# A change to a kernel

A Trainium2 kernel in raw Bass. Each change is traced through the code before it is run; then its result is given, and at the end why.

## The inputs

From the reference program:

~~~python
kernel_name = 'mk_gnn_preln_d2_gnn_r8_8e4a7e'
_drawn_inputs = setup_inputs
def setup_inputs(seed: int=0):
    np.random.seed(seed)
    _w = jnp.asarray
    def _rec_inputs():
        import jax
        import jax.numpy as jnp
        _gk = jax.random.key(seed)
        x = -0.0002117 + 1 * jax.random.normal(jax.random.fold_in(_gk, 1), (3125, 1024), jnp.float32)
        src = jax.random.randint(jax.random.fold_in(_gk, 2), (50000,), 0, 3125, jnp.int32)
        dst = jax.random.randint(jax.random.fold_in(_gk, 3), (50000,), 0, 3125, jnp.int32)
        _o = jnp.argsort(dst, stable=True)
        src = src[_o]
        dst = dst[_o]
        return (x, src, dst)
    x, src, dst = _rec_inputs()
    def _L0_gnn_setup():
        import jax, jax.numpy as jnp
        import numpy as np
        N = 3125
        E = 50000
        H = 4
        C = 256
        D_IN = 1024
        NEG_SLOPE = 0.2
        key = jax.random.key(seed)
        k1, k2, k3, k4, k5, k6 = jax.random.split(key, 6)
        x = jax.random.normal(k1, (N, D_IN), dtype=jnp.float32)
        edge_index = jax.random.randint(k2, (2, E), 0, N, dtype=jnp.int64)
        scale = 1.0 / np.sqrt(D_IN)
        W = jax.random.normal(k3, (D_IN, H * C), dtype=jnp.float32) * scale
        att_src = jax.random.normal(k4, (H, C), dtype=jnp.float32) * 0.1
        att_dst = jax.random.normal(k5, (H, C), dtype=jnp.float32) * 0.1
        bias = jax.random.normal(k6, (H * C,), dtype=jnp.float32) * 0.01
        return {'x': x, 'edge_index': edge_index, 'W': W, 'att_src': att_src, 'att_dst': att_dst, 'bias': bias}
    _L0_gnn_all = _L0_gnn_setup()
    _L0_gnn_in = {k: v for k, v in _L0_gnn_all.items() if k in ('W', 'att_src', 'att_dst', 'bias')}
    del _L0_gnn_all
    def _L1_gnn_setup():
        import jax, jax.numpy as jnp
        import numpy as np
        NEG_SLOPE = 0.1
        EPS = 1e-05
        key = jax.random.key(seed)
        k1, k2, k3, k4, k5 = jax.random.split(key, 5)
        N, E, DIN, DOUT = (1250, 20000, 1024, 1024)
        x = jax.random.normal(k1, (N, DIN), dtype=jnp.float32)
        W = jax.random.normal(k2, (DIN, DOUT), dtype=jnp.float32) * 0.02
        a = jax.random.normal(k3, (1, 2 * DOUT), dtype=jnp.float32) * 0.02
        src = jax.random.randint(k4, (E,), 0, N, dtype=jnp.int64)
        dst = jax.random.randint(k5, (E,), 0, N, dtype=jnp.int64)
        return {'x': x, 'W': W, 'a': a, 'src': src, 'dst': dst}
    _L1_gnn_all = _L1_gnn_setup()
    _L1_gnn_in = {k: v for k, v in _L1_gnn_all.items() if k in ('W', 'a')}
    del _L1_gnn_all
    return {'x': x, 'src': src, 'dst': dst, 'L0_gnn_W': _L0_gnn_in['W'], 'L0_gnn_att_src': _L0_gnn_in['att_src'], 'L0_gnn_att_dst': _L0_gnn_in['att_dst'], 'L0_gnn_bias': _L0_gnn_in['bias'], 'L1_gnn_W': _L1_gnn_in['W'], 'L1_gnn_a': _L1_gnn_in['a']}
def setup_inputs(seed=0):
    import zlib
    import numpy as np
    out = dict(_drawn_inputs(seed))
    spreads = {}
    factors = {'L0_gnn_bias': 7.729, 'L1_gnn_a': 4.539}
    for name, (base, spread) in spreads.items():
        noise = np.random.default_rng([zlib.crc32(name.encode()), seed]).standard_normal(out[name].shape)
        drawn = base * np.exp(spread * noise) if base else spread * noise
        out[name] = jnp.asarray(drawn.astype(out[name].dtype))
    for name, factor in factors.items():
        out[name] = (out[name] * factor).astype(out[name].dtype)
    return out
~~~

## The kernel

This version passes the check below. Parts that the changes do not touch are left out, as marked.

~~~python
from contextlib import ExitStack
import concourse.bass as bass
from concourse import mybir
F32 = mybir.dt.float32
F32R = mybir.dt.float32r
BF16 = mybir.dt.bfloat16
F16 = mybir.dt.float16
U32 = mybir.dt.uint32
I32 = mybir.dt.int32
ALU = mybir.AluOpType
ACT = mybir.ActivationFunctionType
AX_X = mybir.AxisListType.X
P = 128
N = 3125
D = 1024
H = 4
C = D // H
E = 50000
SLOPE0 = 0.2
SLOPE1 = 0.1
LN_EPS = 1e-5
SUM_EPS = 1e-5
NEG = -1.0e30
TILES = -(-N // P)
NP = TILES * P
TAIL = N - (TILES - 1) * P
KC = D // P
HALF = 512
CX = C + 1
GT = 5
G = TILES // GT
GW = GT * P
EP = 125
ER = E // EP
# ... lines 35 to 42 stand in the diff
def hold(eng, passed, sem, value):
    eng.wait_ge(sem, value)
    eng.sem_inc(passed, 1)
def build(nc, x, src, dst, w0, att_src, att_dst, bias, w1, a1, out):
    counts = nc.dram_tensor("counts", [NP * NP, 1], F32, kind="Internal").ap()
    table = nc.dram_tensor("edge_table", [NP * NP, 1], F32, kind="Internal").ap()
    table2 = table.rearrange("(d s) o -> d (s o)", s=NP)
    arow_d = nc.dram_tensor("a_src_rows", [H * TILES, P], F32, kind="Internal").ap()
    trow_d = nc.dram_tensor("dst_term_rows", [G * 2 * H * GT, P], F32, kind="Internal").ap()
    agg_d = nc.dram_tensor("attention_sums", [H, NP, CX], F32, kind="Internal").ap()
    x1_d = nc.dram_tensor("x1", [NP, D], F32, kind="Internal").ap()
    alrow_d = nc.dram_tensor("al_rows", [TILES, P], F32, kind="Internal").ap()
    low_d = nc.dram_tensor("h2_low", [NP, D], F32R, kind="Internal").ap()
    ctx = ExitStack()
    with ctx:
        ident = ctx.enter_context(nc.sbuf_tensor("ident", [P, P], F32))
        crowded = ctx.enter_context(nc.sbuf_tensor("crowded", [P, 1], I32))
        with ExitStack() as both:
            xp = both.enter_context(nc.sbuf_tensor("xp", [P, TILES, H, CX], F32))
            a_src = both.enter_context(nc.sbuf_tensor("a_src", [P, TILES * H], F32))
            a_dst = both.enter_context(nc.sbuf_tensor("a_dst", [P, TILES * H], F32))
            with ExitStack() as edges:
                key = edges.enter_context(nc.sbuf_tensor("key", [P, EX], F32))
                phase1(nc, x, src, dst, w0, att_src, att_dst, table, table2, arow_d,
                       ident, xp, a_src, a_dst, key, crowded)
                any_edges(nc, table, counts, ident, key, crowded)
            phase2(nc, table2, arow_d, trow_d, agg_d, ident, xp, a_src, a_dst)
        with ExitStack() as both:
            h2 = both.enter_context(nc.sbuf_tensor("h2", [P, TILES * D], F32R))
            al = both.enter_context(nc.sbuf_tensor("al", [P, TILES], F32))
            ar = both.enter_context(nc.sbuf_tensor("ar", [P, TILES], F32))
            phase3(nc, x, bias, w1, a1, agg_d, x1_d, alrow_d, low_d, ident, h2, al, ar)
            phase4(nc, table2, alrow_d, x1_d, low_d, ident, h2, ar, out)
def phase1(nc, x, src, dst, w0, att_src, att_dst, table, table2, arow_d,
           ident, xp, a_src, a_dst, key, crowded):
    ctx = ExitStack()
    with ctx:
        def sb(name, shape, dt=F32):
            return ctx.enter_context(nc.sbuf_tensor(name, shape, dt))
        def sem(name):
            return ctx.enter_context(nc.semaphore(name))
        w_sb = sb("w0_sb", [P, KC, D])
        att_bc = sb("att_bc", [P, 2, D])
        xt = [sb(f"xt{k}", [P, D]) for k in range(2)]
        ht = [sb(f"ht{k}", [P, D]) for k in range(2)]
        hT = [sb(f"hT{k}", [P, KC, P]) for k in range(2)]
        stats = sb("stats", [P, 2, 6])
        mv = sb("mv", [P, 2])
        std = sb("std", [P, 1])
        rstd = sb("rstd", [P, 1])
        nbias = sb("nbias", [P, 1])
        prod = sb("prod", [P, C])
        asd = [sb(f"asd{k}", [P, 2, H]) for k in range(2)]
        a_hm = sb("a_hm", [P, H * TILES])
        a_rows = sb("a_rows", [H * TILES, P])
        neg = sb("neg", [P, 1, GW])
        e_src = sb("e_src", [P, EX], I32)
        e_dst = sb("e_dst", [P, EX], I32)
        equal = [sb(f"equal{k}", [P, HALO + ER], BF16) for k in range(2)]
        later = sb("later", [P, ER], BF16)
        before = sb("before", [P, ER], BF16)
        back = sb("back", [P, 2, ER])
        bad = sb("bad", [P, 1])
        bad_all = sb("bad_all", [P, 1])
        lnc = sb("lnc", [P, ER])
        skip = sb("skip", [P, ER])
        idx = sb("idx", [P, ER], U32)
        idx_st = [sb(f"idx_st{k}", [P, EB], U32) for k in range(2)]
        lnc_st = [sb(f"lnc_st{k}", [P, EB]) for k in range(2)]
        eps = sb("eps", [P, 1])
        tp = ctx.enter_context(nc.psum_tensor("tp", [P, KC * P], F32))
        mm = [ctx.enter_context(nc.psum_tensor(f"mm{k}", [P, D], F32)) for k in range(2)]
        edges_in = sem("edges_in")
        weights_in = sem("weights_in")
        x_in = [sem(f"x_in{k}") for k in range(2)]
        neg_set = sem("neg_set")
        ones_set = sem("ones_set")
        table_clear = sem("table_clear")
        consts = sem("consts")
        stats_done = sem("stats_done")
        aggr_done = sem("aggr_done")
        std_done = sem("std_done")
        rstd_done = sem("rstd_done")
        norm_done = sem("norm_done")
        h_done = sem("h_done")
        h_used = sem("h_used")
        hT_done = sem("hT_done")
        mm_done = sem("mm_done")
        xp_copied = sem("xp_copied")
        scored = sem("scored")
        scores_kept = sem("scores_kept")
        a_hm_done = sem("a_hm_done")
        a_T_done = sem("a_T_done")
        a_rows_done = sem("a_rows_done")
        a_rows_out = sem("a_rows_out")
        pads_set = sem("pads_set")
        key_done = sem("key_done")
        compared = sem("compared")
        tallied = sem("tallied")
        edge_math = sem("edge_math")
        bad_set = sem("bad_set")
        bad_done = sem("bad_done")
        bad_summed = sem("bad_summed")
        ln_in = sem("ln_in")
        ln_done = sem("ln_done")
        idx_done = sem("idx_done")
        staged = sem("staged")
        lnc_out = [sem(f"lnc_out{k}") for k in range(2)]
        passed = sem("passed_phase1")
        block = ctx.enter_context(nc.Block())
        @block.sync
        def _(sp):
            sp.sem_inc(h_done, 2)
            sp.wait_ge(pads_set, 2)
            for e_sb, e_in in ((e_dst, dst), (e_src, src)):
                near = e_in.rearrange("(p t) -> p t", t=ER)
                sp.dma_start(e_sb[0:EP, HALO:HALO + ER], near).then_inc(edges_in, 16)
                sp.dma_start(e_sb[1:EP, 0:HALO], near[0:EP - 1, ER - HALO:ER]).then_inc(edges_in, 16)
                sp.dma_start(e_sb[0:EP - 1, HALO + ER:EX], near[1:EP, 0:HALO]).then_inc(edges_in, 16)
# ... lines 162 to 167 stand in the diff
            for k, att in enumerate((att_src, att_dst)):
                sp.dma_start(att_bc[:, k, :],
                             att.rearrange("h c -> (h c)").rearrange("(o n) -> o n", o=1).to_broadcast([P, D]))\
                    .then_inc(weights_in, 16)
            with sp.Fori(1, TILES // 2) as r:
                i = r * 2
                for k in range(2):
                    load(i + k, k)
            load(TILES - 1, 0, TAIL)
            sp.wait_ge(a_rows_done, 1)
            sp.dma_start(arow_d, a_rows[:, :]).then_inc(a_rows_out, 16)
            sp.wait_ge(a_rows_out, 16)
        @block.gpsimd
        def _(pool):
            pool.memset(neg[:, :, :], NEG).then_inc(neg_set, 1)
            pool.memset(ident[:, :], 0.0).then_inc(consts, 1)
            pool.wait_ge(consts, 1)
            pool.affine_select(out=ident[:, :], in_=ident[:, :], compare_op=ALU.not_equal, fill=1.0,
                               base=0, pattern=[[-1, P]], channel_multiplier=1).then_inc(consts, 1)
            pool.wait_ge(bad_done, 1)
            pool.partition_all_reduce(bad_all[:, :], bad[:, :], P, bass.bass_isa.ReduceOp.add)\
                .then_inc(bad_summed, 1)
            pool.wait_ge(table_clear, 16 * TILES)
            pool.wait_ge(idx_done, 1)
            pool.wait_ge(ln_done, 2)
            def write_counts(b, k):
                cols = bass.ds(b * EB, EB)
                pool.tensor_copy(idx_st[k][:, :], idx[:, cols]).then_inc(staged, 1)
                pool.tensor_copy(lnc_st[k][:, :], lnc[:, cols]).then_inc(staged, 1)
                hold(pool, passed, staged, 2 * b + 2)
                for j in range(EB):
                    pool.indirect_dma_start(
                        out=table, out_offset=bass.IndirectOffsetOnAxis(ap=idx_st[k][:, j:j + 1], axis=0),
                        in_=lnc_st[k][:, j:j + 1], in_offset=None,
                        bounds_check=NP * NP - 1, oob_is_err=False).then_inc(lnc_out[k], 16)
            blocks = ER // EB
            for k in range(2):
                write_counts(k, k)
            with pool.Fori(1, blocks // 2) as r:
                b = r * 2
                for k in range(2):
                    hold(pool, passed, lnc_out[k], b * (8 * EB))
                    write_counts(b + k, k)
            for k in range(2):
                pool.wait_ge(lnc_out[k], ER * 8)
        @block.scalar
        def _(act):
            def normalise(i, k):
                act.wait_ge(aggr_done, i + 1)
                act.activation(std[:, :], mv[:, 1:2], ACT.Sqrt, bias=eps[:, :]).then_inc(std_done, 1)
                act.wait_ge(norm_done, i + 1)
                act.wait_ge(h_used, i + 1)
                act.activation(ht[k][:, :], xt[k][:, :], ACT.Relu, bias=nbias[:, :], scale=rstd[:, :])\
                    .then_inc(h_done, 1)
            def keep_transposed(i, k):
                act.wait_ge(h_used, i + 3)
                act.wait_ge(mm_done, i + 1)
                act.activation(hT[k][:, :, :].rearrange("p k n -> p (k n)"), tp[:, :], ACT.Copy)\
                    .then_inc(hT_done, 1)
            def keep_xp(i, k):
# ... lines 228 to 251 stand in the diff
                    keep_transposed(i + k + 1, 1 - k)
                    normalise(i + k + 2, k)
                    keep_xp(i + k, k)
            keep_transposed(TILES - 2, 1)
            normalise(TILES - 1, 0)
            keep_xp(TILES - 3, 0)
            keep_transposed(TILES - 1, 0)
            keep_xp(TILES - 2, 1)
            keep_xp(TILES - 1, 0)
            act.wait_ge(a_T_done, 1)
            act.activation(a_rows[:, :], tp[0:H * TILES, 0:P], ACT.Copy).then_inc(a_rows_done, 1)
        @block.vector
        def _(dve):
            dve.memset(e_dst[:, :], -1).then_inc(pads_set, 1)
            dve.memset(e_src[:, :], -1).then_inc(pads_set, 1)
            dve.memset(later[:, :], 0.0).then_inc(tallied, 1)
            dve.memset(before[:, :], 0.0).then_inc(tallied, 1)
            dve.memset(xp[:, :, :, C:CX], 1.0).then_inc(ones_set, 1)
            dve.memset(eps[:, :], LN_EPS).then_inc(ones_set, 1)
            def statistics(i, k, rounds):
                dve.wait_ge(x_in[k], rounds * 16)
                for j in range(2):
                    dve.bn_stats(stats[:, j, :], xt[k][:, j * HALF:(j + 1) * HALF]).then_inc(stats_done, 1)
                hold(dve, passed, stats_done, 2 * i + 2)
                dve.bn_aggr(mv[:, :], stats[:, :, :].rearrange("p a b -> p (a b)")).then_inc(aggr_done, 1)
                dve.wait_ge(std_done, i + 1)
                dve.reciprocal(rstd[:, :], std[:, :]).then_inc(rstd_done, 1)
                dve.wait_ge(rstd_done, i + 1)
                dve.scalar_tensor_tensor(out=nbias[:, :], in0=mv[:, 0:1], scalar=-1.0, in1=rstd[:, :],
                                         op0=ALU.mult, op1=ALU.mult).then_inc(norm_done, 1)
                dve.wait_ge(h_done, i + 3)
            def score(i, k):
                dve.wait_ge(mm_done, i + 3)
                for h in range(H):
                    for j in range(2):
                        dve.tensor_tensor_reduce(out=prod[:, :], in0=mm[k][:, h * C:(h + 1) * C],
                                                 in1=att_bc[:, j, h * C:(h + 1) * C], scale=1.0, scalar=0.0,
                                                 op0=ALU.mult, op1=ALU.add, accum_out=asd[k][:, j, h:h + 1])\
                            .then_inc(scored, 1)
                        dve.wait_ge(scored, i * (2 * H) + 2 * h + j + 1)
                dve.tensor_copy(a_src[:, bass.ds(i * H, H)], asd[k][:, 0, :]).then_inc(scores_kept, 1)
                dve.tensor_copy(a_dst[:, bass.ds(i * H, H)], asd[k][:, 1, :]).then_inc(scores_kept, 1)
            mine = slice(HALO, HALO + ER)
            def compare(k, slot):
                dve.tensor_tensor(equal[slot][:, :], key[:, 0:HALO + ER], key[:, bass.ds(k, HALO + ER)],
                                  ALU.is_equal).then_inc(compared, 1)
            def tally(k, slot):
                dve.wait_ge(compared, k)
                dve.wait_ge(tallied, k * 2)
                dve.tensor_tensor(later[:, :], later[:, :], equal[slot][:, mine], ALU.add).then_inc(tallied, 1)
                dve.tensor_tensor(before[:, :], before[:, :], equal[slot][:, bass.ds(k * -1 + HALO, ER)],
                                  ALU.add).then_inc(tallied, 1)
            def two_comparisons(r):
                k = r * 2 + 1
                for j in range(2):
                    dve.wait_ge(tallied, (k + j) * 2)
                    compare(k + j + 1, 1 - j)
                    tally(k + j, j)
            def index_edges():
                dve.tensor_tensor(back[:, 0, :], e_dst[:, mine], e_dst[:, HALO - 1:HALO + ER - 1],
                                  ALU.subtract).then_inc(edge_math, 1)
                dve.tensor_tensor(back[:, 1, :], e_dst[:, mine], e_dst[:, 0:ER],
                                  ALU.subtract).then_inc(edge_math, 1)
                dve.wait_ge(edge_math, 2)
                dve.tensor_scalar(back[:, 0, :], back[:, 0, :], 0.0, None, ALU.is_lt).then_inc(edge_math, 1)
                dve.tensor_scalar(back[:, 1, :], back[:, 1, :], 1.0, None, ALU.is_lt).then_inc(edge_math, 1)
                dve.wait_ge(edge_math, 4)
                dve.tensor_reduce(bad[0:EP, :], back[0:EP, :, :].rearrange("p a b -> p (a b)"), AX_X, ALU.max)\
                    .then_inc(bad_done, 1)
                dve.wait_ge(bad_done, 1)
                dve.wait_ge(tallied, 2 * HALO)
                dve.tensor_scalar(lnc[:, :], later[:, :], 1.0, None, ALU.add).then_inc(ln_in, 1)
                dve.tensor_scalar(back[:, 0, :], key[:, mine], 0.0, None, ALU.is_lt).then_inc(edge_math, 1)
                dve.wait_ge(edge_math, 5)
                dve.tensor_tensor(back[:, 0, :], back[:, 0, :], before[:, :], ALU.add).then_inc(edge_math, 1)
                dve.wait_ge(bad_summed, 1)
                dve.wait_ge(edge_math, 6)
                dve.tensor_scalar(back[:, 0, :], back[:, 0, :], bad_all[:, :], None, ALU.add)\
                    .then_inc(edge_math, 1)
                dve.tensor_copy(crowded[:, :], bad_all[:, :]).then_inc(edge_math, 1)
                dve.wait_ge(edge_math, 8)
                dve.tensor_scalar(skip[:, :], back[:, 0, :], 0.0, OOB, ALU.is_gt, ALU.mult)\
                    .then_inc(edge_math, 1)
                dve.wait_ge(edge_math, 9)
                dve.tensor_tensor(idx[:, :], skip[:, :], key[:, mine], ALU.add).then_inc(idx_done, 1)
                dve.wait_ge(ln_done, 1)
                dve.scalar_tensor_tensor(out=lnc[:, :], in0=later[:, :], scalar=0.5, in1=lnc[:, :],
                                         op0=ALU.is_gt, op1=ALU.mult).then_inc(ln_done, 1)
            dve.memset(bad[:, :], 0.0).then_inc(bad_set, 1)
            dve.wait_ge(bad_set, 1)
            dve.wait_ge(edges_in, 96)
            dve.scalar_tensor_tensor(out=key[:, :], in0=e_dst[:, :], scalar=float(NP), in1=e_src[:, :],
# ... lines 344 to 356 stand in the diff
                    statistics(r * 2 + k + 2, k, r + 2)
                    score(r * 2 + k, k)
            statistics(TILES - 1, 0, TILES // 2 + 1)
            score(TILES - 3, 0)
            score(TILES - 2, 1)
            score(TILES - 1, 0)
            dve.wait_ge(scores_kept, 2 * TILES)
            dve.tensor_copy(a_hm[:, :].rearrange("p (h t) -> p h t", h=H),
                            a_src[:, :].rearrange("p (t h) -> p h t", h=H)).then_inc(a_hm_done, 1)
        @block.tensor
        def _(pe):
            def transpose_h(i, k):
                pe.wait_ge(h_done, i + 3)
                pe.wait_ge(hT_done, i)
                for c in range(KC):
                    last = pe.transpose(tp[:, c * P:(c + 1) * P], ht[k][:, c * P:(c + 1) * P], ident[:, :])
                last.then_inc(h_used, 1)
            def project(i, k):
                pe.wait_ge(hT_done, i + 1)
                pe.wait_ge(xp_copied, i + 1)
                for c in range(KC):
                    for f in range(2):
                        last = pe.matmul(mm[k][:, f * HALF:(f + 1) * HALF], hT[k][:, c, :],
                                         w_sb[:, c, f * HALF:(f + 1) * HALF], start=c == 0, stop=c == KC - 1)
                last.then_inc(mm_done, 1)
            pe.sem_inc(xp_copied, 2)
            pe.wait_ge(consts, 2)
            pe.wait_ge(weights_in, 48)
            transpose_h(0, 0)
            with pe.Fori(0, TILES // 2) as r:
                i = r * 2
                for k in range(2):
                    transpose_h(i + k + 1, 1 - k)
                    project(i + k, k)
            project(TILES - 1, 0)
            pe.wait_ge(a_hm_done, 1)
            pe.wait_ge(hT_done, TILES)
            pe.transpose(tp[0:H * TILES, 0:P], a_hm[:, :], ident[:, :]).then_inc(a_T_done, 1)
def any_edges(nc, table, counts, ident, key, crowded):
    with ExitStack() as ctx:
        flag = nc.values_load(crowded[0:1, 0:1], min_val=0, max_val=P)
        ctx.enter_context(nc.If(flag > 0))
        ctx.enter_context(ExitStack())
        def sb(name, shape, dt=F32):
            return ctx.enter_context(nc.sbuf_tensor(name, shape, dt))
        def sem(name):
            return ctx.enter_context(nc.semaphore(name))
        zeros = sb("zeros", [P, NP])
        below = sb("below", [P, P])
        col = sb("col", [P, 1])
        spread = sb("spread", [P, P])
        same = sb("same", [P, P])
        same_low = sb("same_low", [P, P])
        times = sb("times", [P, 1])
        first = sb("first", [P, 1])
        skip1 = sb("skip1", [P, 1])
        idx1 = sb("idx1", [P, 1], U32)
        seen = sb("seen", [P, 1])
        ln_seen = sb("ln_seen", [P, 1])
        turned = ctx.enter_context(nc.psum_tensor("turned", [P, P], F32))
        set_up = sem("set_up")
        zeroed = sem("zeroed")
        col_math = sem("col_math")
        turned_done = sem("turned_done")
        idx_ready = sem("idx_ready")
        seen_clear = sem("seen_clear")
        seen_in = sem("seen_in")
        seen_done = sem("seen_done")
        ln_seen_done = sem("ln_seen_done")
        written = sem("written")
        col_written = sem("col_written")
        passed = sem("passed_any_edges")
        block = ctx.enter_context(nc.Block())
        @block.sync
        def _(sp):
            sp.wait_ge(set_up, 1)
            with sp.Fori(0, TILES) as i:
                sp.dma_start(rows(counts.rearrange("(d s) o -> d (s o)", s=NP), i), zeros[:, :])\
                    .then_inc(zeroed, 16)
        @block.gpsimd
        def _(pool):
# ... lines 438 to 444 left out
            with pool.Fori(0, ER) as c:
# ... lines 446 to 459 left out
        def _(act):
            with act.Fori(0, ER) as c:
                act.wait_ge(seen_done, c + 1)
                act.activation(ln_seen[:, :], seen[:, :], ACT.Ln).then_inc(ln_seen_done, 1)
        @block.tensor
        def _(pe):
            with pe.Fori(0, ER) as c:
# ... lines 467 to 469 left out
        def _(dve):
            dve.wait_ge(set_up, 3)
            with dve.Fori(0, ER) as c:
# ... lines 473 to 475 left out
                step(1, dve.tensor_copy(col[:, :], key[:, bass.ds(c + HALO, 1)]))
                step(2, dve.tensor_copy(spread[:, :], col[:, :].to_broadcast([P, P])))
# ... lines 478 to 489 left out
def phase2(nc, table2, arow_d, trow_d, agg_d, ident, xp, a_src, a_dst):
# ... lines 491 to 502 left out
    assert VS >= H and CW <= GW and CH * CW == NP and ITEMS % 2 == 0 and STEPS % VS == 0 and COPY < STEPS - 1
# ... lines 504 to 509 left out
    with ctx:
        def sb(name, shape, dt=F32):
            return ctx.enter_context(nc.sbuf_tensor(name, shape, dt))
        def sem(name):
            return ctx.enter_context(nc.semaphore(name))
# ... lines 515 to 517 left out
        L = sb("L", [P, TILES, GW])
        t12 = [sb(f"t12_{k}", [P, 2, GW]) for k in range(2)]
        v = [sb(f"v{k}", [P, GW]) for k in range(VS)]
# ... lines 521 to 563 left out
        def _(sp):
            def load_item(g, item, first=False):
                c, dt = divmod(item, GT)
                if dt == 0 and first:
                    if c >= 2:
                        hold(sp, passed, maxed, (item - GT) * H + H)
                    for h in range(H):
                        sp.dma_start(a_src_chunk(c, h, first),
                                     arow_v[h:h + 1, c * CW:(c + 1) * CW].to_broadcast([P, CW])).then_inc(bc2_in[c % 2], 16)
                elif dt == 0:
                    hold(sp, passed, maxed, (g * ITEMS + item) * H + H)
                    sp.dma_start(bc[:, :, :], arow_v[:, c * CW:(c + 1) * CW].rearrange("(o h) c -> o h c", o=1)
                                 .to_broadcast([P, H, CW])).then_inc(bc_in, 16)
                hold(sp, passed, maxed, (g * ITEMS + item) * H)
                sp.dma_start(nat[item % 2][:, :], table2[bass.ds(g * GW + dt * P, P), c * CW:(c + 1) * CW])\
                    .then_inc(nat_in[item % 2], 16)
            def store_sums(g, h):
                unit = g * H + h
                hold(sp, passed, acc_free, unit * GT + 2 * GT)
                sp.dma_start(agg_d[h, bass.ds(g * GW, GW), :].rearrange("(t p) c -> p t c", p=P),
                             stage[:, :, :]).then_inc(agg_out, 16)
            def load_terms(g, h, first=False):
# ... lines 586 to 588 left out
                sp.dma_start(t12[h % 2][:, :, :],
                               rows_g.rearrange("(k h t) p -> h k (t p)", k=2, h=H)[h:h + 1, :, :]
                               .to_broadcast([P, 2, GW])).then_inc(t12_in[h % 2], 16)
# ... lines 592 to 616 left out
            with sp.Fori(1, G - 1) as g:
                group(g, True)
            group(G - 1, False)
            store_sums(G - 1, H - 1)
            sp.wait_ge(agg_out, 16 * G * H + 16)
        @block.gpsimd
        def _(pool):
            def load_block(g, s):
                hold(pool, passed, L_turned, g * TILES + max(s + 1, 2))
                pool.dma_start(blk[s % 2][:, :, :],
                               table2[bass.ds(g * GW, GW), s * P:(s + 1) * P].rearrange("(t p) c -> p t c", p=P))\
                    .then_inc(blk_in[s % 2], 16)
            pool.sem_inc(L_turned, 2)
            with pool.Fori(0, G) as g:
# ... lines 631 to 633 left out
        def _(act):
# ... lines 635 to 639 left out
            def fill(g, s):
                act.wait_ge(L_turned, g * TILES + s + 3)
                act.activation(L[:, s, :], lt[:, 0:GW], ACT.Copy).then_inc(L_filled, 1)
# ... lines 643 to 661 left out
            with act.Fori(0, G - 1) as g:
                group(g, True)
            group(G - 1, False)
        @block.tensor
        def _(pe):
# ... lines 667 to 700 left out
            with pe.Fori(0, G - 1) as g:
                group(g, True)
            group(G - 1, False)
        @block.vector
        def _(dve):
# ... lines 706 to 795 left out
            with dve.Fori(1, G - 1) as g:
                group(g, True)
            group(G - 1, False)
            keep_sums(G - 1, H - 1)
def phase3(nc, x, bias, w1, a1, agg_d, x1_d, alrow_d, low_d, ident, h2, al, ar):
    HC = KC // 2
    ctx = ExitStack()
    with ctx:
        def sb(name, shape, dt=F32):
            return ctx.enter_context(nc.sbuf_tensor(name, shape, dt))
        def sem(name):
            return ctx.enter_context(nc.semaphore(name))
# ... lines 808 to 834 left out
        x_in = [sem(f"xb_in{k}") for k in range(2)]
# ... lines 836 to 862 left out
        def _(sp):
            def load_x(i, k, rounds, size=P):
                hold(sp, passed, h_done, i + 1)
                hold(sp, passed, x1_out[k], rounds * 16)
                sp.dma_start(xt[k][0:size, :], rows(x, i, size)).then_inc(x_in[k], 16)
# ... lines 868 to 871 left out
            def store(i, k):
                hold(sp, passed, x1_done, i + 1)
                sp.dma_start(rows(x1_d, i), xt[k][:, :]).then_inc(x1_out[k], 16)
# ... lines 875 to 881 left out
            sp.dma_start(bias_bc[:, :], bias.rearrange("(o n) -> o n", o=1).to_broadcast([P, D]))\
# ... lines 883 to 890 left out
            sp.dma_start(a_bc[:, :, :].rearrange("p k n -> p (k n)"), a1.to_broadcast([P, 2 * D])).then_inc(a_in, 16)
            with sp.Fori(0, TILES // 2 - 1) as r:
# ... lines 893 to 907 left out
        def _(pool):
            with pool.Fori(0, TILES) as i:
                hold(pool, passed, low_done, i + 3)
                pool.dma_start(rows(low_d, i), low[:, :]).then_inc(low_out, 16)
            pool.wait_ge(low_out, 16 * TILES)
        @block.scalar
        def _(act):
# ... lines 915 to 938 left out
            with act.Fori(0, TILES // 2 - 1) as r:
# ... lines 940 to 956 left out
        def _(dve):
            def finish_layer(i, k, rounds):
# ... lines 959 to 966 left out
                dve.wait_ge(x_in[k], rounds * 16)
# ... lines 968 to 1030 left out
            with dve.Fori(1, TILES // 2 - 1) as r:
# ... lines 1032 to 1039 left out
        def _(pe):
# ... lines 1041 to 1062 left out
            with pe.Fori(0, TILES // 2) as r:
# ... lines 1064 to 1072 left out
def phase4(nc, table2, alrow_d, x1_d, low_d, ident, h2, ar, out):
# ... lines 1074 to 1081 left out
    with ctx:
        def sb(name, shape, dt=F32):
            return ctx.enter_context(nc.sbuf_tensor(name, shape, dt))
        def sem(name):
            return ctx.enter_context(nc.semaphore(name))
# ... lines 1087 to 1090 left out
        w = [sb(f"w{k}", [P, GW]) for k in range(WS)]
        w_high = [sb(f"w_high{k}", [P, GW], F32R) for k in range(WS)]
        w_low = [sb(f"w_low{k}", [P, GW], F32R) for k in range(WS)]
        h2_low = [sb(f"h2_low{k}", [P, HALF], F32R) for k in range(WS)]
        raw = [sb(f"raw{k}", [P, GW]) for k in range(2)]
        w_sum = sb("w_sum", [P, GW])
# ... lines 1097 to 1131 left out
        def _(sp):
            def load_L(g, n):
# ... lines 1134 to 1137 left out
                sp.dma_start(w[n % WS][:, :], table2[dt * P:(dt + 1) * P, bass.ds(g * GW, GW)])\
                    .then_inc(L_in[n % WS], 16)
            def load_x1(g, f, last=False):
                hold(sp, passed, y_out, (g * 2 + f) * 16 + (32 if last and f == 1 else 16))
                sp.dma_start(y[:, :, :], x1_d[bass.ds(g * GW, GW), f * HALF:(f + 1) * HALF]
                             .rearrange("(t p) c -> p t c", p=P)).then_inc(x1_in, 16)
            def store(g, f, last=False):
# ... lines 1145 to 1147 left out
                sp.dma_start(out[bass.ds(g * GW, whole * P), cols].rearrange("(t p) c -> p t c", p=P),
# ... lines 1149 to 1164 left out
            sp.dma_start(neg_al[:, :], alrow_d.rearrange("t p -> (t p)").rearrange("(o n) -> o n", o=1)
                         .to_broadcast([P, NP])).then_inc(al_in, 16)
            group(0, first=True)
            with sp.Fori(1, G - 1) as g:
                group(g)
            group(G - 1, last=True)
            store(G - 1, 1, last=True)
            sp.wait_ge(y_out, 16 + 16 * (2 * G + 2))
        @block.gpsimd
        def _(pool):
            with pool.Fori(0, G) as g:
# ... lines 1176 to 1181 left out
        def _(act):
# ... lines 1183 to 1225 left out
            with act.Fori(1, G) as g:
                group(g)
            round_weights(G - 1, STEPS - 1)
            keep(G - 1, 1)
            exp_minus(2 * G - 1)
        @block.vector
        def _(dve):
            def score(g, n):
                dt = n % TILES
                cols = bass.ds(g * GW, GW)
# ... lines 1236 to 1303 left out
            with dve.Fori(1, G) as g:
                group(g)
            for n in range(STEPS - LAG, STEPS):
                split_weights(G - 1, n)
            add_plus(2 * G - 1, 1)
            finish(2 * G - 1)
        @block.tensor
        def _(pe):
# ... lines 1312 to 1344 left out
            with pe.Fori(0, G) as g:
# ... lines 1346 to 1363 left out
~~~

## The check

Each version is built for the chip and then run in the instruction-level simulator with its race detector on. The run must end, and the outputs must be finite and agree with the reference within bounds. A version can fail by a data race, a semaphore race, a deadlock, NaN or inf, wrong values, a read of memory that it has not written, or a refusal by the build. The simulator fills memory that was never written with NaN and refuses most reads of bytes that still belong to an earlier tile.

## Change 1, to the kernel above

~~~diff
--- before.py
+++ after.py
@@ -35,8 +35,8 @@
 HALO = 49
 EX = HALO + ER + HALO
 OOB = float(1 << 25)
+LOAD_AFTER = 13
 EB = 20
-FIRST = 6
 assert TILES == G * GT and EP * ER == E and ER % (2 * EB) == 0 and HALO % 2 == 1
 def rows(table, tile, size=P):
     return table[bass.ds(tile * P, size), :]
@@ -162,6 +162,7 @@
             def load(i, k, size=P):
                 hold(sp, passed, h_done, i + 1)
                 sp.dma_start(xt[k][0:size, :], rows(x, i, size)).then_inc(x_in[k], 16)
+            sp.wait_ge(table_clear, 16 * LOAD_AFTER)
             for k in range(2):
                 load(k, k)
             sp.dma_start(w_sb[:, :, :], w0.rearrange("(k p) n -> p k n", p=P)).then_inc(weights_in, 16)
@@ -228,24 +229,18 @@
                 act.wait_ge(scores_kept, 2 * i + 2)
                 act.activation(xp[:, i, :, 0:C], mm[k][:, :].rearrange("p (h c) -> p h c", h=H), ACT.Copy)\
                     .then_inc(xp_copied, 1)
-            def clear(i):
-                act.dma_start(rows(table2, i).rearrange("p (g w) -> p g w", w=GW),
-                              neg[:, :, :].to_broadcast([P, G, GW])).then_inc(table_clear, 16)
             act.sem_inc(h_used, 2)
             act.sem_inc(mm_done, 2)
             act.wait_ge(neg_set, 1)
-            for k in range(2):
-                act.wait_ge(x_in[k], 16)
-            with act.Fori(0, TILES // 2) as i:
-                clear(i)
+            with act.Fori(0, TILES) as i:
+                act.dma_start(rows(table2, i).rearrange("p (g w) -> p g w", w=GW),
+                              neg[:, :, :].to_broadcast([P, G, GW])).then_inc(table_clear, 16)
+            act.wait_ge(ln_in, 1)
+            act.activation(lnc[:, :], lnc[:, :], ACT.Ln).then_inc(ln_done, 1)
             act.wait_ge(ones_set, 2)
             normalise(0, 0)
             normalise(1, 1)
-            with act.Fori(TILES // 2, TILES) as i:
-                clear(i)
             keep_transposed(0, 0)
-            act.wait_ge(ln_in, 1)
-            act.activation(lnc[:, :], lnc[:, :], ACT.Ln).then_inc(ln_done, 1)
             with act.Fori(0, TILES // 2 - 1) as r:
                 i = r * 2
                 for k in range(2):
@@ -344,13 +339,11 @@
                                      op0=ALU.mult, op1=ALU.add).then_inc(key_done, 1)
             dve.wait_ge(key_done, 1)
             compare(1, 0)
-            with dve.Fori(0, FIRST) as r:
+            with dve.Fori(0, HALO // 2) as r:
                 two_comparisons(r)
+            index_edges()
             statistics(0, 0, 1)
             statistics(1, 1, 1)
-            with dve.Fori(FIRST, HALO // 2) as r:
-                two_comparisons(r)
-            index_edges()
             dve.wait_ge(weights_in, 48)
             with dve.Fori(0, TILES // 2 - 1) as r:
                 for k in range(2):
~~~

### Trace

1. The hunks, in order.
 - Constants: `FIRST = 6` goes, `LOAD_AFTER = 13` comes.
 - SP: `sp.wait_ge(table_clear, 16 * LOAD_AFTER)` before the first two `load` calls; touches `table_clear`.
 - ACT: the helper `clear(i)` and the two waits on `x_in[k]` go; all 25 clears of `table2` are issued in one loop; the wait on `ln_in` and the `Ln` on `lnc` move before `normalise(0, 0)`.
 - DVE: all `HALO // 2` = 24 trips of `two_comparisons` and `index_edges()` come before `statistics(0, 0, 1)`; touches `equal`, `later`, `before`, `back`, `lnc`, `idx`, `key`, `bad`.

2. Names. `FIRST` was used in `Fori(0, FIRST)` and `Fori(FIRST, HALO // 2)`; both are gone. Diff line 36's `EB = 20` stays. Another use in phase1 would have to lie in printed lines, and none has it. `LOAD_AFTER` is a module constant read inside `phase1`. The name `clear` had two callers, both removed.

3. Constants: ER = 50000/125 = 400, EX = 498, TILES = 25, NP = 3200, GT = 5, G = 5, GW = 640. Each clear increments `table_clear` by 16; 25 clears give 400. SP waits for 208. Pool waits for 400, the full total.

4. Is SP's wait for 208 a semaphore race? The 25 clears all increment one semaphore with no wait between them. The Trainium skill says a DMA raises its semaphore in parts by up to 16 engines that finish independently, so 208 may be met by partial increments of later clears. What matters is what the wait protects. SP then loads `xt[k]` from `x`, which no clear touches; the wait only delays the loads. But the check counts as a race "a wait that different increments can meet".

5. Does the simulator flag that as a semaphore race? In the kernel that passes there is a similar construction: in `weights_in`, three DMAs increment and the wait is for 48, the total. `edges_in` has six, waited for 96, the total. `any_edges` zeroes with `zeroed` in a loop. `lnc_out[k]` has 20 DMAs outstanding per wait, `hold(pool, passed, lnc_out[k], b * (8 * EB))`: for r=1, b=2, k=0 the wait is 320 = 20·16, at which point exactly 20 DMAs on slot 0 have been issued; each wait stands for everything issued. So the passing code's waits on multi-DMA semaphores always equal the sum of all issued so far.

6. Follow the other cases. `x_in[k]`: `load` is preceded by `hold(sp, passed, h_done, i + 1)`; h_done starts at 2, so load(2) waits for 3, which follows normalise(0), which is after `statistics` waited x_in[0] ≥ 16. One outstanding per semaphore. In phase2 the `hold(pool, passed, L_turned, ...)` before each `blk_in[s % 2]` and the `nat_in[item % 2]`, `t12_in[h % 2]` pairs again keep one semaphore per in-flight slot. `x1_out[k]`, `L_in[n % WS]` likewise. The whole kernel is split so that, on its DMA semaphores, no wait stands at an intermediate count while later increments can arrive.

7. Can the later increments actually be in flight when SP waits at 208? ACT issues `act.dma_start(...)` for i = 0 to 24 in `with act.Fori(0, TILES) as i:` with nothing between. By trip 13 (i = 12) the issued total is 208; trips i = 13 to 24 follow at once. Nothing in ACT waits for SP before issuing them. So the wait at 208 can be met by 208 of 400 increments from differing DMAs. Completion is not FIFO per issuing engine, as the Trainium skill states. The increments that meet the wait are thus unordered with it: some engines' increments of clear 14 can land before the last increments of clear 13. This is the listed form of a semaphore race.

8. Was an intermediate count present on `table_clear` before the change? The earlier wait was only the pool's `16 * TILES`, the full total, met by exactly the whole set. The new wait is therefore the first one at a partial DMA count.

9. What about compute increments? `hold(sp, passed, h_done, i + 1)` waits on intermediate counts, but those come from a single in-order engine after its `sp.sem_inc(h_done, 2)`. `h_done` has two writers, SP's 2 and ACT's; SP itself waits after its own inc. `hold` also increments `passed` after some waits; the new plain `sp.wait_ge` lacks it. What `passed` is for is not stated, though it marks that the engine got past the wait; it does not order DMAs with each other.

10. Deadlock check. DVE: memsets, then `key` after `edges_in` ≥ 96; SP issues the edge loads before the new wait. SP's wait needs 13 clears, which need ACT past `neg_set`, raised by the first pool instruction. No cycle. ACT then waits on `ln_in` ≥ 1. That comes in `index_edges` after `tallied` ≥ 2·HALO = 98: two memsets plus k = 1..48, two each = 98. Good: `two_comparisons` r = 0..23 tallies k = 1..48.

11. `index_edges` on DVE waits `bad_summed`, which Pool raises after `bad_done`; no dependence on ACT. It then waits `ln_done` ≥ 1, raised by ACT's `Ln` after `ln_in`. ACT has only the clears and `neg_set` before that. Then ACT waits `ones_set` ≥ 2, set at DVE's start, and `aggr_done` from `statistics(0, 0, 1)`. No cycle.

12. `compare(49, ...)`: initial `compare(1, 0)`; r = 23 gives k = 47, `compare(48)`, `compare(49, 0)` from j = 1 with slot 1-1 = 0. Columns 49 to 498 of `key`, EX = 498, in bounds. The final compare writes `equal[0]` unread, as the same trip count did in two loops.

13. Does DVE read `xt` with a proper wait after reordering? `statistics(0, 0, 1)` waits `x_in[0]` ≥ 16; ACT's `normalise` reads `xt` after `norm_done`. The removed ACT waits on `x_in` only delayed the clears. `Ln` in place on `lnc` follows `ln_in`, and DVE's read-modify follows `ln_done`. Pool's `lnc` read follows `ln_done` ≥ 2 and `idx_done`, `table_clear` ≥ 400. All closed.

14. `stats`, `std` and `rstd` counts are unchanged: `statistics(1, 1, 1)` waits `h_done` ≥ 4 at its end, ACT's second `normalise` gives 4. `keep_transposed(0, 0)` follows with `h_used` ≥ 3 from PE's `transpose_h(0, 0)`, which waits for `weights_in` ≥ 48, issued by SP after the loads. No cycle.

15. Weighing. Data dependences, counts and progress all close. The one fault is the wait at 208 on a semaphore that 25 unordered DMAs raise to 400. Its values would be harmless, yet the check names a wait that different increments can meet, and on this code it occurs on every schedule, since ACT never pauses at 13. Whether the detector flags a wait that protects no data is the remaining doubt. The forecast is a semaphore race at the new SP wait.

Verdict before the run: it fails with a semaphore race (chance of passing: 30 in 100).

### Result

The version failed with a semaphore race.

~~~text
SemaphoreRace: SP (I-62) waits for semaphore $106 table_clear >= 208, which can be met by Activation (I-435) (incremented it to 16), Activation (I-435) (incremented it to 32), Activation (I-435) (incremented it to 48), Activation (I-435) (incremented it to 64), Activation (I-435) (incremented it to 80), Activation (I-435) (incremented it to 96), Activation (I-435) (incremented it to 112), Activation (I-435) (incremented it to 128), Activation (I-435) (incremented it to 144), Activation (I-435) (incremented it to 160), Activation (I-435) (incremented it to 176), Activation (I-435) (incremented it to 192), Activation (I-435) (incremented it to 208) and also by Activation (I-435) (incremented it to 208), Activation (I-435) (incremented it to 224), Activation (I-435) (incremented it to 240), Activation (I-435) (incremented it to 256), Activation (I-435) (incremented it to 272), Activation (I
~~~

## Trying a fix

Step 7 found this fault: SP (I-62) waits for table_clear >= 208 while Activation (I-435) raises it past 208 without pausing. The first LOAD_AFTER clears need a semaphore of their own, waited for at its total, and Pool must wait for both totals.

~~~diff
--- before.py
+++ after.py
@@ -118,4 +118,5 @@
         neg_set = sem("neg_set")
         ones_set = sem("ones_set")
+        first_clear = sem("first_clear")
         table_clear = sem("table_clear")
         consts = sem("consts")
@@ -163,5 +164,5 @@
                 hold(sp, passed, h_done, i + 1)
                 sp.dma_start(xt[k][0:size, :], rows(x, i, size)).then_inc(x_in[k], 16)
-            sp.wait_ge(table_clear, 16 * LOAD_AFTER)
+            sp.wait_ge(first_clear, 16 * LOAD_AFTER)
             for k in range(2):
                 load(k, k)
@@ -189,5 +190,6 @@
             pool.partition_all_reduce(bad_all[:, :], bad[:, :], P, bass.bass_isa.ReduceOp.add)\
                 .then_inc(bad_summed, 1)
-            pool.wait_ge(table_clear, 16 * TILES)
+            pool.wait_ge(first_clear, 16 * LOAD_AFTER)
+            pool.wait_ge(table_clear, 16 * (TILES - LOAD_AFTER))
             pool.wait_ge(idx_done, 1)
             pool.wait_ge(ln_done, 2)
@@ -233,7 +235,11 @@
             act.sem_inc(mm_done, 2)
             act.wait_ge(neg_set, 1)
-            with act.Fori(0, TILES) as i:
+            def clear(i, cleared):
                 act.dma_start(rows(table2, i).rearrange("p (g w) -> p g w", w=GW),
-                              neg[:, :, :].to_broadcast([P, G, GW])).then_inc(table_clear, 16)
+                              neg[:, :, :].to_broadcast([P, G, GW])).then_inc(cleared, 16)
+            with act.Fori(0, LOAD_AFTER) as i:
+                clear(i, first_clear)
+            with act.Fori(LOAD_AFTER, TILES) as i:
+                clear(i, table_clear)
             act.wait_ge(ln_in, 1)
             act.activation(lnc[:, :], lnc[:, :], ACT.Ln).then_inc(ln_done, 1)
~~~

The first 13 clears raise first_clear to exactly 208 and the other 12 raise table_clear to 192, so each wait stands at a total that only its full set can meet. Pool still waits for all 25 clears before it scatters. SP's wait depends only on ACT past neg_set, so no cycle arises. One more semaphore is taken. The remaining risk is a second fault in the reordered ACT or DVE work that the first error hid. Chance of passing: 88 in 100.

The patched version passed the check.

The run confirms that the patched version builds, ends without a race and agrees with the reference; it was not run on a chip. The patch cures the fault: SP's wait now stands for the first 13 clears and for no later one. It adds no wait on ACT, keeps all parts of the change, and costs one semaphore and a second wait on Pool. The printed lines show no other place to mend.

## Why change 1 failed

For a wait for at least a count, an increment that it did not count, but that could take the place of one it counted, is safe only when it is ordered after the wait or after the increments that were counted. Clears 13 to 24 are ordered after neither: the Trainium skill's page on DMA states that completion is not FIFO per issuing engine. Before the change, the printed wait on `table_clear` was Pool's, at the full total.

A chip would not give wrong data through the failing wait: the loads write `xt` from `x`, which no clear touches, and Pool still waits for 400.

The trace in hindsight. The forecast was right, by the real cause. Step 7 decided it, and step 8 added that no earlier wait on this semaphore stood at a partial count. Steps 4, 7 and 15 say that the check names or lists "a wait that different increments can meet"; the printed check says only "a semaphore race", and that wording fits the message instead. Step 2 misplaces `EB = 20`, which is line 38 before the change and 39 after. Neither slip touches the forecast. The recounts hold: 13·16 = 208, 25·16 = 400, 2 + 2·48 = 98 tallies, 20·16 = 320 per `lnc_out` slot. Steps 5 and 6 rest partly on left-out lines where they speak of the whole kernel ("always", "no wait stands at an intermediate count"). The result settles the doubt of step 15: the detector objects even though the wait protects no data. The trace named no second fault, and the patched version showed none in the check.

To carry over. When a wait at a partial count is added on a semaphore that a run of unpaused DMAs raises, check whether later DMAs can be in flight at that point; if they can, the count does not say which ones landed.
